# A change to a kernel

A Trainium2 kernel in raw Bass. Each change is traced through the code before it is run; then its result is given, and at the end why.

## The inputs

From the reference program:

~~~python
kernel_name = 'mk_xattn_seq_d2_seqx_r4_4d7997'
~~~

The reference program's inputs, by name, type and shape:

~~~text
x: float32 [64, 128, 256]
ctx_1024: float32 [64, 128, 256]
L0_xattn_ln_q_g: float32 [256]
L0_xattn_ln_q_b: float32 [256]
L0_xattn_ln_k_g: float32 [256]
L0_xattn_ln_k_b: float32 [256]
L0_xattn_ln_v_g: float32 [256]
L0_xattn_ln_v_b: float32 [256]
L0_xattn_Wq: float32 [16, 64, 256]
L0_xattn_Wk: float32 [16, 64, 256]
L0_xattn_Wv: float32 [16, 64, 256]
L0_xattn_fc_w: float32 [256, 1024]
L0_xattn_fc_b: float32 [256]
L0_xattn_rel_bias: float32 [1023]
L0_xattn_ln2_g: float32 [256]
L0_xattn_ln2_b: float32 [256]
L0_xattn_W1: float32 [1024, 256]
L0_xattn_b1: float32 [1024]
L0_xattn_W2: float32 [256, 1024]
L0_xattn_b2: float32 [256]
L1_xattn_Wq: float32 [256, 256]
L1_xattn_bq: float32 [256]
L1_xattn_Wk: float32 [256, 16]
L1_xattn_bk: float32 [16]
L1_xattn_Wv: float32 [256, 16]
L1_xattn_bv: float32 [16]
L1_xattn_Wo: float32 [256, 256]
L1_xattn_bo: float32 [256]
L1_xattn_Wg: float32 [512, 256]
L1_xattn_bg: float32 [256]
L1_xattn_rms_w: float32 [256]
~~~

## The kernel

This version passes the check below. Parts that the changes do not touch are left out, as marked.

~~~python
from contextlib import ExitStack
import numpy as np
import concourse.bass as bass
from concourse import mybir
F32 = mybir.dt.float32
F32R = mybir.dt.float32r
ALU = mybir.AluOpType
ACT = mybir.ActivationFunctionType
P = 128
HI, LO = 0, 1
BANKS, BANK = 8, 512
class Bank:
    tile, giver = None, None
    def __getitem__(self, key):
        return self.tile[key]
    def give(self, token):
        self.giver = token
class Step:
    def __init__(self, engine, name, value, by, work, after, place):
        self.engine, self.name, self.value, self.by, self.work = engine, name, value, by, work
        self.after, self.place = after, place
class Steps:
    ENGINES = ("sync", "tensor", "vector", "scalar", "gpsimd")
    TABLE = {"gelu": "gelu", "exps0": "exp", "exps1": "exp", "tanh": "exp"}
    LENGTH = dict(
        x_turned=0.43, c_turned=0.43, rawc_turned=0.43, h_turned=0.43, x2_turned=0.43, proj_qk=1.31, proj_v=1.31,
        proj_kv1=1.2, proj_q1=1.75, scores=1.0, scores1=0.45, probs0_turned=0.43, probs1_turned=0.43, pv=1.0,
        pv1=1.0, fc=1.35, w1=1.35, w2=1.45, out_mm=2.6, center=0.43,
score_max0=0.85, score_max1=0.85, neg_max0=0.08, neg_max1=0.08, sum_inv0=0.1, sum_inv1=0.1, k_out=0.8, v_out=0.6, probs0_out_v=0.6, probs1_out_v=0.6, o_lo=0.6, x_lo=0.6, c_lo=0.6, h_lo=0.6,
        hid_hi=0.6, hid_lo=1.15, o1_out=0.33, k1_out=0.25, ag=0.6, gate=0.15, x_hat=0.4, x1=0.6, x2=0.6,
        ln0_stats=0.6, ln2_stats=0.3, x_norm=0.33, c_norm=0.33, h_norm=0.33, kblock_lo=1.05, q1_lo=1.6,
# ... lines 32 to 38 stand in the diff
    ISSUE = 0.1
    def __init__(self, nc, ctx, tiles):
        self.nc, self.ctx, self.tiles = nc, ctx, tiles
        self.sem, self.count, self.engine_of = {}, {}, {}
        self.steps = []
        self.queue = {e: [] for e in self.ENGINES}
        self.place = 0.0
    def step(self, engine, name, work, after=(), by=1):
        if name not in self.sem:
            self.sem[name] = self.ctx.enter_context(self.nc.semaphore(name))
            self.count[name], self.engine_of[name] = 0, engine
        assert self.engine_of[name] == engine
        self.count[name] += by
        after = [token for token in after if token is not None]
        self.steps.append(Step(engine, name, self.count[name], by, work, after, self.place))
        return name, self.count[name]
    def order(self):
# ... lines 56 to 63 left out
        free = [(0.0, i, None) for i in range(len(self.tiles))]
# ... lines 65 to 78 left out
        while left:
# ... lines 80 to 100 left out
            for t in s.after:
                if not isinstance(t, Bank):
                    waits.append(t)
                elif t.tile is None:
# ... lines 105 to 107 left out
                    if last_reader is not None:
                        waits.append(last_reader)
            if token in freed_by:
                free.append((ends[token] + self.HANDOVER, freed_by[token].index, token))
            self.queue[s.engine].append((s, waits))
        self.clock = clock
    def load(self, name, work, after=()):
        return self.step("sync", name, work, after, by=16)
    def replay(self, engine, eng):
        passed = {}
        for s, waits in self.queue[engine]:
            for name, value in waits:
                if passed.get(name, 0) < value:
                    passed[name] = value
                    eng.wait_ge(self.sem[name], value)
            s.work(eng).then_inc(self.sem[s.name], s.by)
def two_block_xattn(nc, t):
    NBATCH, SEQ, D = t["x"].shape
    GROUP = 2
    NG = NBATCH // GROUP
    KD = D // P
    TOK = GROUP * SEQ
    F = t["wq_t"].shape[1]
    H0 = 16
    HS = F // H0
    NC_F = F // P
    QUAD = BANK // SEQ
    NQ = H0 // QUAD
    QC = QUAD * HS // P
    QW = QUAD * HS
    H1 = 16
    HD = D // H1
    HPC = P // HD
# ... lines 141 to 147 left out
    with ExitStack() as ctx:
        S = Steps(nc, ctx, [ctx.enter_context(nc.psum_tensor(f"bank{i}", [P, BANK], F32)) for i in range(BANKS)])
        step, load = S.step, S.load
        def sb(name, shape, dt=F32):
            return ctx.enter_context(nc.sbuf_tensor(name, shape, dt))
        wq = sb("wq", [P, 2, KD, F], F32R)
        wk = sb("wk", [P, 2, KD, F], F32R)
        wv = sb("wv", [P, 2, KD, F], F32R)
        wfc = sb("wfc", [P, 2, NC_F, D], F32R)
# ... lines 157 to 168 stand in the diff
        winb = sb("winb", [P, SEQ])
        block_of = sb("block_of", [P, HPC])
        head_of = sb("head_of", [P, QUAD])
        ones = sb("ones", [P, P])
        half_exp = sb("half_exp", [P, 4])
# ... lines 174 to 188 stand in the diff
        normed = sb("normed", [P, NT, D])
        stats = sb("stats", [P, 4, 6])
        moments = sb("moments", [P, 4, 2])
        rstd = sb("rstd", [P, 4])
        stats2 = sb("stats2", [P, GROUP, 6])
        moments2 = sb("moments2", [P, GROUP, 2])
        rstd2 = sb("rstd2", [P, GROUP])
        xT = sb("xT", [P, 2, KD, TOK], F32R)
        cT = sb("cT", [P, 2, KD, TOK], F32R)
        hT = sb("hT", [P, 2, KD, TOK], F32R)
        rawcT = sb("rawcT", [P, KD, TOK])
# ... lines 200 to 203 left out
        NS = 4
        soft = sb("soft", [P, NS, QUAD, SEQ])
        softT = sb("softT", [P, NS, QUAD, SEQ])
# ... lines 207 to 211 left out
        HH = NC_F // 2
        hid = sb("hid", [P, HH, TOK])
        hidS = sb("hidS", [P, 2, HH, TOK], F32R)
        x2T = sb("x2T", [P, KD, TOK])
        UW = QUAD * HD
# ... lines 217 to 229 left out
        sumsq = sb("sumsq", [P, 1])
        rrms = sb("rrms", [P, 1])
        def f32(ap):
            return ap.bitcast(F32)
        def mm3(pe, out, stat, mov, first, last, **kw):
# ... lines 235 to 263 stand in the diff
            pool.memset(ident[:], 0.0)
            pool.memset(center[:], -1.0 / SEQ)
            pool.memset(winb[:], 0.0)
            pool.memset(block_of[:], 1.0)
            return pool.memset(vpad[:], 0.0)
        filled = step("gpsimd", "filled", pool_consts)
        def pool_select(pool):
# ... lines 271 to 276 left out
            return pool.affine_select(out=block_of[:], in_=block_of[:], compare_op=ALU.is_ge, fill=0.0, base=0,
                                      pattern=[[-HD, HPC]], channel_multiplier=1)
        selected = step("gpsimd", "selected", pool_select, [filled])
        def pool_select2(pool):
            pool.affine_select(out=winb[:], in_=winb[:], compare_op=ALU.is_ge, fill=MASKED,
                               base=WINDOW_HALF, pattern=[[-1, SEQ]], channel_multiplier=1)
            return pool.affine_select(out=block_of[:], in_=block_of[:], compare_op=ALU.is_ge, fill=0.0,
                                      base=HD - 1, pattern=[[HD, HPC]], channel_multiplier=-1)
# ... lines 285 to 344 stand in the diff
        col_read = [None, None]
# ... lines 346 to 364 stand in the diff
                for k in range(KD):
# ... lines 366 to 372 stand in the diff
        bank = Bank()
# ... lines 374 to 395 stand in the diff
                for i, src in enumerate(sources):
                    last = v.bn_stats(st[:, i, :], src)
                return last
            a = step("vector", f"{tag}_stats", bn, after)
            def aggregate(v):
# ... lines 401 to 430 left out
        def fetch(g):
            s = g % 2
            done["x", (g,)] = load(f"load_x{s}", lambda sp: sp.dma_start(
                X[:, s, :, :], t["x"][g * GROUP:(g + 1) * GROUP].rearrange("b t d -> t b d")), [of("x1", g - 2)])
            done["c", (g,)] = load("load_c", lambda sp: sp.dma_start(
                C[:], t["ctx"][g * GROUP:(g + 1) * GROUP].rearrange("b t d -> t b d")),
                [of("c_norm", g - 1), of("rawc_turned", g - 1)])
        def front_stats(g):
            s = g % 2
            done["ln", (g,)] = layernorm_stats(
                "ln0", [X[:, s, b, :] for b in range(GROUP)] + [C[:, b, :] for b in range(GROUP)],
                stats, moments, rstd, [of("x", g), of("c", g), of("x_norm", g - 1), of("c_norm", g - 1)])
        def front_norm(g, which):
            name = "xc"[which]
            pieces, tokens = [], []
            for b in range(GROUP):
                src = X[:, g % 2, b, :] if which == 0 else C[:, b, :]
                slot, token = normalise(name, src, moments, rstd, which * GROUP + b, [of("ln", g)])
                pieces.append(slot)
                tokens.append(token)
            done[name + "_norm", (g,)] = tokens[-1]
            state[name, g] = pieces
        def front_turn(g, which):
            name, dst = "xc"[which], (xT, cT)[which]
            pieces = state.pop((name, g))
            bank, turned = to_feature_major(name, [normed[:, s, :] for s in pieces], [of(name + "_norm", g)])
# ... lines 457 to 459 left out
            lo = split_out(name, bank, lambda part: dst[:, part, :, :].rearrange("p k n -> p (k n)"), turned, readers)
            done[name + "T", (g,)] = lo
        def turn_raw(g):
            bank, turned = to_feature_major("rawc", [C[:, b, :] for b in range(GROUP)], [of("c", g)])
            done["rawc_turned", (g,)] = turned
            done["raw", (g,)] = step("scalar", "rawc_copy", lambda a: a.copy(
                rawcT[:].rearrange("p k n -> p (k n)"), bank[:]),
                                     [turned, of("proj_kv1", g - 1)])
            bank.give(done["raw", (g,)])
        def proj_kv1(g):
# ... lines 470 to 482 stand in the diff
            done["v1", (g,)] = step("vector", "k1_out", lambda v: v.tensor_tensor(
                v1[:, g % NK1, :, :], bank[:, TOK:TOK + GROUP * HD].rearrange("p (b e) -> p b e", b=GROUP),
                bv1[:].unsqueeze(1).broadcast_to([P, GROUP, HD]), ALU.add), [of("vpad", g - NK1, GROUP - 1)])
            bank.give(done["v1", (g,)])
        def proj_qk(g, Q):
            s = Q % 2
            for w, src, dst, bias, name in ((wq, xT, qT, bq, "q"), (wk, cT, kT, bk, "k")):
                bank = Bank()
                def mms(pe, w=w, src=src, bank=bank):
                    for c in range(QC):
                        cols = slice((Q * QC + c) * P, (Q * QC + c + 1) * P)
                        for k in range(KD):
# ... lines 495 to 501 stand in the diff
                        for c in range(QC):
                            i = Q * QC + c
# ... lines 504 to 510 stand in the diff
                            i = Q * QC + c
# ... lines 512 to 518 stand in the diff
        def prev_quad(g, Q):
            n = g * NQ + Q - 2
            return n // NQ, n % NQ
        def last_unit(g, Q):
            return g, 2 * Q + 1
        def proj_v(g, Q):
            s = Q % 2
            bank = Bank()
            def mms(pe):
                for b in range(GROUP):
                    for k in range(KD):
# ... lines 530 to 536 stand in the diff
        def biased_max(bank, bias_tile, scale, scored, slot):
            def add_max(v):
                for h in range(QUAD):
# ... lines 540 to 546 stand in the diff
        def exponentials(key):
            slot, scale, m = state[key]
            def exps(a):
                for h in range(QUAD):
                    last = a.activation(soft[:, slot, h, :], soft[:, slot, h, :], ACT.Exp,
                                        bias=neg_max[:, slot, h:h + 1], scale=scale,
                                        accum_out=row_sum[:, slot, h:h + 1])
                return last
            state[key] = (slot, step("scalar", "exps" + key[0][1], exps, [m]))
        def divide(key):
            slot, e = state[key]
            r = step("vector", "sum_inv" + key[0][1], lambda v: v.reciprocal(inv_sum[:, slot, :], row_sum[:, slot, :]), [e])
            state[key] = (slot, step("gpsimd", "norm_" + key[0], lambda p: p.tensor_tensor(
                soft[:, slot, :, :], soft[:, slot, :, :],
                inv_sum[:, slot, :].unsqueeze(2).broadcast_to([P, QUAD, SEQ]), ALU.mult), [e, r]))
        def turn_probs(block, slot, normed_token, on_scalar):
            bank = Bank()
            def transposes(pe):
                for h in range(QUAD):
# ... lines 566 to 577 stand in the diff
        def tiles(m):
            return m // 2, m % 2 * HS, [(c, b) for c in range(QC) for b in range(GROUP)]
        def scores(g, m):
            Q, r, which = tiles(m)
            s = Q % 2
            bank = Bank()
            def mms(pe):
                for h, (c, b) in enumerate(which):
# ... lines 586 to 588 left out
            mm = done["scores", (g, m)] = step("tensor", "scores", mms, [of("q", g, Q), of("k", g, Q), bank])
# ... lines 590 to 594 left out
        def pv0(g, Q):
            s = Q % 2
            bank = Bank()
            units = [(slot, token, r) for slot, token, r in
                     (state.pop(("a0", g, m)) + (tiles(m)[1],) for m in (2 * Q, 2 * Q + 1))]
            def mms(pe):
                for h, (c, b) in enumerate(tiles(2 * Q)[2]):
                    col = (b * QC + c) * SEQ
                    for slot, _, r in units:
                        last = pe.matmul(bank[r:r + HS, col:col + SEQ], V[:, s, b, c * P + r:c * P + r + HS],
                                         softT[:, slot, h, :], start=True, stop=True)
# ... lines 606 to 612 stand in the diff
            if Q == 0:
                state["fc"] = Bank()
            bank = state["fc"]
            token = state["oT"]
            def mms(pe):
                for b in range(GROUP):
                    for c in range(QC):
                        last = mm3(pe, bank[:, b * D:(b + 1) * D], lambda part: OT[:, part, b, c, :],
# ... lines 621 to 627 stand in the diff
            bank = state["fc"]
            xb = step("gpsimd", "x_plus_fcb", lambda p: p.tensor_tensor(
                X[:, s, :, :], X[:, s, :, :], fcb[:].unsqueeze(1).broadcast_to([P, GROUP, D]), ALU.add),
# ... lines 631 to 637 stand in the diff
            for b in range(GROUP):
                slot, token = normalise("h", xs[:, b, :], moments2, rstd2, b, [rs])
                pieces.append(slot)
                tokens.append(token)
            done["x1b", (g,)] = step("gpsimd", "x1_plus_b2", lambda p: p.tensor_tensor(
                xs, xs, b2[:].unsqueeze(1).broadcast_to([P, GROUP, D]), ALU.add), [tokens[-1], consts])
            state["h", g] = (pieces, tokens)
        def turn_h(g):
            pieces, tokens = state.pop(("h", g))
            bank, turned = to_feature_major("h", [normed[:, s, :] for s in pieces], tokens)
            for s in pieces:
                scratch_free[s] = turned
            lo = split_out("h", bank, lambda part: hT[:, part, :, :].rearrange("p k n -> p (k n)"), turned, [of("w1", g - 1, 1)])
            done["hT", (g,)] = lo
        def mlp_in(g, half, pair):
            bank = Bank()
            first = half * HH + pair * 2
            def mms(pe):
                for c in range(2):
                    for k in range(KD):
                        last = mm3(pe, bank[:, c * TOK:(c + 1) * TOK],
# ... lines 659 to 671 stand in the diff
            flat = hid[:].rearrange("p c n -> p (c n)")
            act = step("scalar", "gelu", lambda a: a.activation(flat, flat, ACT.Gelu), [state["hid"]])
            hi = step("vector", "hid_hi", lambda v: v.tensor_copy(
                hidS[:, HI, :, :].rearrange("p c n -> p (c n)"), flat), [act, state.get("w2_read")])
            lo = step("vector", "hid_lo", lambda v: v.tensor_tensor(
                hidS[:, LO, :, :].rearrange("p c n -> p (c n)"), flat,
                f32(hidS[:, HI, :, :]).rearrange("p c n -> p (c n)"), ALU.subtract), [hi, act])
            state["hid_read"] = lo
            state["hidS"] = lo
        def mlp_out(g, half, b):
            if half == 0 and b == 0:
                state["w2"] = Bank()
            bank = state["w2"]
            def mms(pe):
                for c in range(HH):
                    last = mm3(pe, bank[:, b * D:(b + 1) * D], lambda part: hidS[:, part, c, b * SEQ:(b + 1) * SEQ],
# ... lines 688 to 694 stand in the diff
            x2 = done["x2", (g,)] = step("vector", "x2", lambda v: v.tensor_tensor(flat, bank[:], flat, ALU.add),
                                         [state["w2_read"], of("x1b", g)])
            bank.give(x2)
        def turn_x2(g):
            bank, turned = to_feature_major("x2", [x1[:, g % 2, b, :] for b in range(GROUP)], [of("x2", g)])
            token = done["x2T", (g,)] = step("scalar", "x2_out", lambda a: a.copy(
                x2T[:].rearrange("p k n -> p (k n)"), bank[:]),
                                             [turned, of("out_mm", g - 1, GROUP - 1)])
            bank.give(token)
        def proj_q1(g):
            bank = Bank()
            def mms(pe):
# ... lines 707 to 711 left out
            mm = step("tensor", "proj_q1", mms, [of("x2T", g), bank, consts])
            halves = [(u, u // 2, slice(u % 2 * UW, u % 2 * UW + UW), slice((1 - u % 2) * UW, (2 - u % 2) * UW))
                      for u in range(NU1)]
            free = of("scores1", g - 1, GROUP - 1, NU1 - 1)
            def hi(a):
# ... lines 717 to 747 left out
        def scores1(g, b, u):
            bank = Bank()
            rows, cols = slice(u % 2 * UW, u % 2 * UW + UW), slice(b * SEQ, (b + 1) * SEQ)
            def mms(pe):
                pe.matmul(bank[:], qS[rows, u, cols], kblock[rows, LO, :, :], start=True, stop=False)
                return pe.matmul(bank[:], qS[:, u, cols], kblock[:, HI, :, :], start=False, stop=True)
            mm = done["scores1", (g, b, u)] = step("tensor", "scores1", mms, [of("q1", g), of("kblock", g, b), bank])
# ... lines 755 to 759 left out
        def pv1(g, b, c):
            if c == 0:
                state["o1"] = Bank()
            bank = state["o1"]
            units = [(slot, token, i * UW) for i, (slot, token) in
                     enumerate(state.pop(("a1", g, b, 2 * c + i)) for i in range(2))]
            def mms(pe):
                for h in range(QUAD):
                    for slot, _, r in units:
                        last = pe.matmul(bank[r:r + UW, c * SEQ:(c + 1) * SEQ], vpad[:, h * UW:(h + 1) * UW],
                                         softT[:, slot, h, :], start=(h == 0), stop=(h == QUAD - 1))
                return last
# ... lines 772 to 778 stand in the diff
                    o1T[:].rearrange("p c n -> p (c n)"), bank[:, 0:KD * SEQ]), [mm, of("out_mm", pg, pb)])
                bank.give(token)
        def out_mm(g, b):
            bank = Bank()
            def mms(pe):
                pe.matmul(bank[:], o1T[:, 0, :], wog[:, 0, :], start=True, stop=False)
                for k in range(KD):
# ... lines 786 to 792 stand in the diff
            bank.give(a0)
            th = step("scalar", "tanh", lambda a: a.activation(gate[:], ag[:, D:2 * D], ACT.Tanh, scale=0.5),
                      [a0, of("mix1", pg, pb)])
            df = step("gpsimd", "mix", lambda p: p.tensor_tensor(ag[:, 0:D], ag[:, 0:D], x1[:, g % 2, b, :], ALU.subtract),
                      [a0, of("mix2", pg, pb)])
            g1 = step("vector", "gate", lambda v: v.tensor_scalar(gate[:], gate[:], 0.5, 0.5, ALU.mult, ALU.add), [th])
            g2 = step("gpsimd", "mix", lambda p: p.tensor_tensor(gate[:], gate[:], ag[:, D:2 * D], ALU.mult), [g1])
            m1 = done["mix1", (g, b)] = step("gpsimd", "mix", lambda p: p.tensor_tensor(
                ag[:, 0:D], ag[:, 0:D], gate[:], ALU.mult), [g2, df])
# ... lines 802 to 825 left out
        work = []
        def spread(start, span, pieces):
            work.extend((start + i * span / len(pieces), piece) for i, piece in enumerate(pieces))
# ... lines 829 to 874 left out
        def block1_pieces(g):
            pieces = [lambda: (spread_k(g, 0), spread_v(g, 0)), lambda: turn_x2(g), lambda: proj_q1(g)]
            units = [(b, u) for b in range(GROUP) for u in range(NU1)]
            for n in range(len(units) + 4):
                if n < len(units):
# ... lines 880 to 882 left out
                    if u == NU1 - 1 and b + 1 < GROUP:
                        pieces.append(lambda b=b: spread_k(g, b + 1))
                if n % 2 == 1 and 0 <= n - 3 < len(units):
                    b, u = units[n - 3]
                    pieces.append(lambda b=b, u=u: pv1(g, b, u // 2))
                    if u // 2 == KD - 1 and b + 1 < GROUP:
                        pieces.append(lambda b=b: spread_v(g, b + 1))
                if 1 <= n and n - 1 < len(units):
                    b, u = units[n - 1]
                    pieces.append(lambda b=b, u=u: turn1(g, b, u))
                if 4 <= n and units[n - 4][1] == NU1 - 1:
# ... lines 894 to 900 stand in the diff
            spread(n, 1.0, attention_pieces(n))
        for g in range(NG):
            start = (g + 1) * UNITS + 3.0
            spread(start, MLP_SPAN, mlp_pieces(g))
            spread(start + MLP_SPAN, BLOCK1_SPAN, block1_pieces(g))
        for S.place, piece in sorted(work, key=lambda w: w[0]):
            piece()
        S.order()
        name, value = done["stored", (NBATCH - 1,)]
        fin = [(S.sem[name], value)]
        block = ctx.enter_context(nc.Block())
        @block.sync
        def _(eng):
            S.replay("sync", eng)
            for sem, value in fin:
                eng.wait_ge(sem, value)
        @block.tensor
        def _(eng):
            S.replay("tensor", eng)
        @block.vector
        def _(eng):
            S.replay("vector", eng)
        @block.scalar
        def _(eng):
            S.replay("scalar", eng)
        @block.gpsimd
        def _(eng):
            S.replay("gpsimd", eng)
def kernel(x, ctx_1024, **w):
    import concourse.bacc as bacc
    from concourse.bass_utils import run_bass_kernel_spmd
    D = x.shape[2]
    T = x.shape[1]
    a = {k.replace("L0_xattn_", "0").replace("L1_xattn_", "1"): v for k, v in w.items()}
    rel = a["0rel_bias"]
# ... lines 936 to 951 stand in the diff
    for name, v in arrays.items():
        v = np.ascontiguousarray(v)
        ins[f"in_{name}"] = v
        tensors[name] = nc.dram_tensor(f"in_{name}", v.shape, mybir.dt.from_np(v.dtype), kind="ExternalInput").ap()
    tensors["out"] = nc.dram_tensor("out_0", x.shape, F32, kind="ExternalOutput").ap()
# ... lines 957 to 959 left out
~~~

## The check

Each version is built for the chip and then run in the instruction-level simulator with its race detector on. The run must end, and the outputs must be finite and agree with the reference within bounds. A version can fail by a data race, a semaphore race, a deadlock, NaN or inf, wrong values, a read of memory that it has not written, or a refusal by the build. The simulator fills memory that was never written with NaN and refuses most reads of bytes that still belong to an earlier tile.

## Change 1, to the kernel above

~~~diff
--- before.py
+++ after.py
@@ -32,7 +32,8 @@
         exps0=1.7, exps1=1.7, q_out=0.72, probs0_out_s=0.48, probs1_out_s=0.48, o_hi=0.48, x_hi=0.48, c_hi=0.48, h_hi=0.48, hid_out=0.72, gelu=2.25,
         q1_out=1.43, x2_out=0.48, rawc_copy=0.48, tanh=0.31, square=0.4, y_out=0.26,
         norm_a0=1.0, norm_a1=1.0, kblock=1.0, vpad=0.33, mix=0.69, rrms=0.46, ln0_rstd=0.96, ln2_rstd=0.63,
-        x_plus_fcb=1.23, x1_plus_b2=1.23, load_x0=2.5, load_x1=2.5, load_c=2.5, store=2.5)
+        x_plus_fcb=1.23, x1_plus_b2=1.23, raw0=5.0, raw1=5.0, raw2=5.0, raw3=5.0, raw4=5.0, consts=14.0, cols_in=2.2, bias_mm=3.3, folded=0.85, wo_wg=0.85, bcol_made=0.2, bias=0.1, filled=1.6, selected=1.0,
+        w_hi=1.0, w_lo=1.2, load_x0=2.5, load_x1=2.5, load_c=2.5, store=2.5)
     TABLE_LOAD = 1.3
     HANDOVER = 0.15
     PATIENCE = 0.1
@@ -157,12 +158,19 @@
         w1 = sb("w1", [P, 2, KD, F], F32R)
         w2 = sb("w2", [P, 2, NC_F, D], F32R)
         wq1 = sb("wq1", [P, KD, D])
-        wkv1 = sb("wkv1", [P, 2, KD, HD])
-        wk1 = sb("wk1", [P, KD, P])
+        wkv1 = sb("wkv1", [P, KD, P + HD])
         wog = sb("wog", [P, KD, 2 * D])
         wgx = sb("wgx", [P, KD, D])
-        gains = sb("gains", [P, 3 + 1, KD])
-        shifts = sb("shifts", [P, 3 + 1, KD])
+        NORMS = 4
+        cols = sb("cols", [P, t["cols"].shape[1]])
+        at = iter(np.cumsum([0] + 2 * NORMS * [KD] + [NC_F, KD, KD, 1]).tolist())
+        first = [next(at) for _ in range(2 * NORMS + 5)]
+        gains = [cols[:, first[i]:first[i + 1]] for i in range(NORMS)]
+        shifts = [cols[:, first[NORMS + i]:first[NORMS + i + 1]] for i in range(NORMS)]
+        b1, bq1, bo_col, bk1 = (cols[:, first[2 * NORMS + i]:first[2 * NORMS + i + 1]] for i in range(4))
+        rows = sb("rows", [P, 5 * D + HD])
+        fcb, b2, bog, rmsw, bv1 = (rows[:, i:j] for i, j in (
+            (0, D), (D, 2 * D), (2 * D, 4 * D), (4 * D, 5 * D), (5 * D, 5 * D + HD)))
         ident = sb("ident", [P, P])
         center = sb("center", [P, P])
         relb = sb("relb", [P, SEQ])
@@ -174,15 +182,6 @@
         bq = sb("bq", [P, NC_F])
         bk = sb("bk", [P, NC_F])
         bv = sb("bv", [P, NC_F])
-        b1 = sb("b1", [P, NC_F])
-        bq1 = sb("bq1", [P, KD])
-        bk1 = sb("bk1", [P, 1])
-        bo_col = sb("bo_col", [P, KD])
-        fcb = sb("fcb", [P, D])
-        b2 = sb("b2", [P, D])
-        bog = sb("bog", [P, 2 * D])
-        bv1 = sb("bv1", [P, HD])
-        rmsw = sb("rmsw", [P, D])
         X = sb("X", [P, 2, GROUP, D])
         C = sb("C", [P, GROUP, D])
         NT = 4
@@ -235,29 +234,18 @@
             pe.matmul(out, stat(LO), mov(HI), start=first, stop=False, **kw)
             pe.matmul(out, stat(HI), mov(LO), start=False, stop=False, **kw)
             return pe.matmul(out, stat(HI), mov(HI), start=False, stop=last, **kw)
-        def bcast(ap):
-            return ap.partition_broadcast(P)
-        small = []
-        for i, n in enumerate(("ln_q", "ln_k", "ln_v", "ln2")):
-            small.append((gains[:, i, :], t[n + "_g"]))
-            small.append((shifts[:, i, :], t[n + "_b"]))
-        small += [(relb[:], t["rel"]), (fcb[:], bcast(t["fc_b"])), (b2[:], bcast(t["b2"])),
-                  (b1[:], t["b1"]), (bq1[:], t["bq1"]), (bo_col[:], t["bo_col"]),
-                  (bog[:, 0:D], bcast(t["bo"])), (bog[:, D:2 * D], bcast(t["bg"])),
-                  (bv1[:], bcast(t["bv1"])), (rmsw[:], bcast(t["rms_w"])),
-                  (wq1[:], t["wq1"].rearrange("(k p) n -> p k n", p=P)),
-                  (wkv1[:, 0, :, :], t["wk1"].rearrange("(k p) n -> p k n", p=P)),
-                  (wkv1[:, 1, :, :], t["wv1"].rearrange("(k p) n -> p k n", p=P)),
-                  (wog[:, :, 0:D], t["wo"].rearrange("(k p) n -> p k n", p=P)),
-                  (wgx[:], t["wg"][D:2 * D, :].rearrange("(k p) n -> p k n", p=P))]
-        small += [(bk1[HD * j:HD * (j + 1), :], t["bk1"].rearrange("(p o) -> p o", o=1)) for j in range(HPC)]
-        def load_small(sp):
-            for dst, src in small[:-1]:
-                sp.dma_start(dst, src).then_inc(S.sem["consts"], 16)
-            return sp.dma_start(*small[-1])
-        S.sem["consts"] = ctx.enter_context(nc.semaphore("consts"))
-        S.count["consts"], S.engine_of["consts"] = 16 * (len(small) - 1), "sync"
-        consts = load("consts", load_small)
+        LOADS, SETUP = -90.0, -80.0
+        S.place = -100.0
+        cols_in = load("cols_in", lambda sp: sp.dma_start(cols[:], t["cols"]))
+        def by_chunk(ap):
+            return ap.rearrange("(k p) n -> p k n", p=P)
+        consts = None
+        for dst, src in ((relb[:], t["rel"]), (rows[:], t["rows"].partition_broadcast(P)),
+                         (wkv1[:], by_chunk(t["wkv1"])), (wq1[:], by_chunk(t["wq1"])),
+                         (wog[:, :, 0:D], by_chunk(t["wo"])), (wgx[:], by_chunk(t["wg"][D:2 * D, :]))):
+            S.place = LOADS + 1.0
+            consts = load("consts", lambda sp, dst=dst, src=src: sp.dma_start(dst, src))
+        S.place = SETUP
         def pool_consts(pool):
             pool.memset(half_exp[:], -0.5)
             pool.memset(ones[:], 1.0)
@@ -285,60 +273,63 @@
         masks = step("gpsimd", "selected", pool_select2, [selected])
         heads_made = step("gpsimd", "selected", lambda p: p.tensor_tensor(
             head_of[:], block_of[:, 0:QUAD], block_of[:, QUAD:2 * QUAD], ALU.add), [masks])
-        stage = [hid[:].rearrange("p a b -> p (a b)"), softT[:, 0:2, :, :].rearrange("p i j n -> p (i j n)")]
-        stage_free = [None, None]
-        HALF = KD * F // 2
-        bias_done = {}
-        def prepare(n, name, src, dst, gain, bias_cols):
-            slot = prepare.count % 2
-            prepare.count += 1
+        stage = [buf.rearrange("p i n -> p (i n)") for buf in (
+            soft[:, 0:2, :, :].rearrange("p s i n -> p (s i) n"), softT[:, 0:2, :, :].rearrange("p s i n -> p (s i) n"),
+            hid[:], softT[:, 2:4, :, :].rearrange("p s i n -> p (s i) n"),
+            soft[:, 2:4, :, :].rearrange("p s i n -> p (s i) n"))]
+        SOFT0, SOFTT0, HID, SOFTT1, SOFT1 = range(5)
+        stage_free, stage_used = [None] * 5, [None] * 5
+        bias_done, split = {}, {}
+        def prepare(name, slot, src, dst, gain=None, shift=None, out_bank=None, n=0):
             buf = stage[slot]
+            use, S.place = S.place, LOADS
             raw = load(f"raw{slot}", lambda sp: sp.dma_start(
                 buf if len(src.shape) == 2 else buf.rearrange("p (c n) -> p c n", c=src.shape[1]), src),
-                [stage_free[slot]])
-            used = None
-            if bias_cols is not None:
-                shift, out_bank = bias_cols
+                [stage_free[slot], stage_used[slot]])
+            used, S.place = None, use
+            if gain is None:
+                hi = step("scalar", "w_hi", lambda a: a.copy(dst(HI), buf), [raw])
+                lo = step("vector", "w_lo", lambda v: v.tensor_tensor(
+                    dst(LO), buf, f32(dst(HI)), ALU.subtract), [raw, hi])
+            else:
                 def bias_mm(pe):
                     for c in range(NC_F):
-                        last = pe.matmul(out_bank[:, c:c + 1], buf[:, c * P:(c + 1) * P], shifts[:, shift, n:n + 1],
+                        last = pe.matmul(out_bank[:, c:c + 1], buf[:, c * P:(c + 1) * P], shift,
                                          start=(n == 0 and c == 0), stop=(n == KD - 1), skip_group_check=True)
                     return last
-                used = step("tensor", "bias_mm", bias_mm, [raw, consts, out_bank])
-                bias_done[name] = used
-            ready = raw
-            if gain is not None:
-                ready = step("vector", "scaled", lambda v: v.tensor_scalar(
-                    buf, buf, gains[:, gain, n:n + 1], None, ALU.mult), [raw, consts, used])
-            hi = step("scalar", "w_hi", lambda a: a.copy(dst(HI), buf), [ready])
-            lo = step("vector", "w_lo", lambda v: v.tensor_tensor(dst(LO), buf, f32(dst(HI)), ALU.subtract),
-                      [ready, hi])
-            stage_free[slot] = lo
-            return lo
-        prepare.count = 0
-        def half_k(w):
-            return lambda n: (lambda part: w[:, part, n, :])
-        def half_c(w):
+                used = bias_done[name] = step("tensor", "bias_mm", bias_mm, [raw, cols_in, out_bank])
+                hi = step("scalar", "w_hi", lambda a: a.activation(
+                    dst(HI), buf, ACT.Identity, scale=gain), [raw, cols_in])
+                lo = step("vector", "w_lo", lambda v: v.scalar_tensor_tensor(
+                    dst(LO), buf, gain, f32(dst(HI)), ALU.mult, ALU.subtract), [raw, cols_in, hi])
+            stage_free[slot], stage_used[slot] = lo, used
+            split[name] = lo
+        def from_norm(name, i, w, src, bias, slots):
+            bank = Bank()
+            for n in range(KD):
+                prepare(name, slots[n], t[src][n * P:(n + 1) * P, :], lambda part, n=n: w[:, part, n, :],
+                        gains[i][:, n:n + 1], shifts[i][:, n:n + 1], bank, n)
+            if name == "w1":
+                made = step("vector", "bias", lambda v: v.tensor_tensor(
+                    bias[:], bank[:, 0:NC_F], bias[:], ALU.add), [bias_done[name], cols_in])
+            else:
+                made = step("vector", "bias", lambda v: v.tensor_copy(bias[:], bank[:, 0:NC_F]), [bias_done[name]])
+            bank.give(made)
+            bias_done[name] = made
+        def plain(name, w, src, slots):
             half = NC_F // 2
-            return lambda n: (lambda part: w[:, part, n * half:(n + 1) * half, :].rearrange("p c n -> p (c n)"))
-        for name, w, idx, src, bias in (("q", wq, 0, "wq_t", bq), ("k", wk, 1, "wk_t", bk), ("v", wv, 2, "wv_t", bv),
-                                        ("1", w1, 3, "w1_t", b1)):
-            bank = Bank()
-            for n in range(KD):
-                prepare(n, name, t[src][n * P:(n + 1) * P, :], half_k(w)(n), idx, (idx, bank))
-            if name == "1":
-                done = step("vector", "bias", lambda v, bank=bank: v.tensor_tensor(
-                    b1[:], bank[:, 0:NC_F], b1[:], ALU.add), [bias_done[name], consts])
-            else:
-                done = step("vector", "bias", lambda v, bank=bank, bias=bias: v.tensor_copy(
-                    bias[:], bank[:, 0:NC_F]), [bias_done[name]])
-            bank.give(done)
-            bias_done[name] = done
-        for w, src in ((wfc, "fc_t"), (w2, "w2_t")):
             for n in range(2):
-                rows = F // 2
-                weights = prepare(n, src, t[src][n * rows:(n + 1) * rows, :].rearrange("(c p) n -> p c n", p=P),
-                                  half_c(w)(n), None, None)
+                prepare(name, slots[n], t[src][n * half * P:(n + 1) * half * P, :].rearrange("(c p) n -> p c n", p=P),
+                        lambda part, n=n: w[:, part, n * half:(n + 1) * half, :].rearrange("p c n -> p (c n)"))
+        from_norm("wq", 0, wq, "wq_t", bq, (SOFT0, SOFTT0))
+        from_norm("wk", 1, wk, "wk_t", bk, (HID, SOFTT1))
+        from_norm("wv", 2, wv, "wv_t", bv, (SOFT1, SOFT0))
+        LOADS, S.place = LOADS + 2.0, 0.5
+        plain("wfc", wfc, "fc_t", (SOFTT0, HID))
+        S.place = 6.0
+        from_norm("w1", 3, w1, "w1_t", b1, (SOFTT1, SOFT1))
+        plain("w2", w2, "w2_t", (HID, SOFTT1))
+        S.place = 4.0
         bcol = x1[:, 0, :, 0:P]
         bank = Bank()
         token = None
@@ -346,19 +337,20 @@
         for c in range(NC_F):
             made = step("vector", "bcol_made", lambda v, c=c: v.tensor_scalar(
                 bcol[:, c % 2, :], ones[:], bv[:, c:c + 1], None, ALU.mult),
-                [filled, bias_done["v"], col_read[c % 2]])
+                [filled, bias_done["wv"], col_read[c % 2]])
             def fold(pe, c=c, bank=bank):
                 pe.matmul(bank[:, 0:D], bcol[:, c % 2, :], f32(wfc[:, HI, c, :]), start=(c == 0), stop=False)
                 return pe.matmul(bank[:, 0:D], bcol[:, c % 2, :], f32(wfc[:, LO, c, :]), start=False,
                                  stop=(c == NC_F - 1))
-            col_read[c % 2] = token = step("tensor", "bias_mm", fold, [made, weights, bank])
+            col_read[c % 2] = token = step("tensor", "folded", fold, [made, split["wfc"], bank])
         fcb_ready = step("vector", "bias", lambda v, bank=bank: v.tensor_tensor(
             fcb[:], bank[:, 0:D], fcb[:], ALU.add), [token, consts])
         bank.give(fcb_ready)
-        wo_t, wga = stage[0][:, 0:KD * D], stage[1][:, 0:KD * D]
-        got = [load(f"raw{i}", lambda sp, dst=dst, src=src: sp.dma_start(
-            dst.rearrange("p (k n) -> p k n", k=KD), src.rearrange("(k p) n -> p k n", p=P)), [stage_free[i]])
-            for i, (dst, src) in enumerate(((wo_t, t["wo_t"]), (wga, t["wg"][0:D, :])))]
+        S.place = 7.0
+        wo_t, wga = stage[SOFT1][:, 0:KD * D], stage[SOFT1][:, KD * D:2 * KD * D]
+        got = [load(f"raw{SOFT1}", lambda sp, dst=dst, src=src: sp.dma_start(
+            dst.rearrange("p (k n) -> p k n", k=KD), by_chunk(src)), [stage_free[SOFT1], stage_used[SOFT1]])
+            for dst, src in ((wo_t, t["wo_t"]), (wga, t["wg"][0:D, :]))]
         for i in range(KD):
             bank = Bank()
             def wo_wg(pe, i=i, bank=bank):
@@ -366,7 +358,7 @@
                     last = pe.matmul(bank[:, 0:D], wo_t[:, k * D + i * P:k * D + (i + 1) * P],
                                      wga[:, k * D:(k + 1) * D], start=(k == 0), stop=(k == KD - 1))
                 return last
-            token = step("tensor", "bias_mm", wo_wg, got + [bank])
+            token = step("tensor", "wo_wg", wo_wg, got + [bank])
             done = step("vector", "bias", lambda v, i=i, bank=bank: v.tensor_copy(
                 wog[:, i, D:2 * D], bank[:, 0:D]), [token])
             bank.give(done)
@@ -374,22 +366,21 @@
         for k in range(KD):
             made = step("vector", "bcol_made", lambda v, k=k: v.tensor_scalar(
                 bcol[:, k % 2, :], ones[:], bo_col[:, k:k + 1], None, ALU.mult), [col_read[k % 2], consts])
-            token = step("tensor", "bias_mm", lambda pe, k=k, bank=bank: pe.matmul(
+            token = step("tensor", "folded", lambda pe, k=k, bank=bank: pe.matmul(
                 bank[:, 0:D], bcol[:, k % 2, :], wga[:, k * D:(k + 1) * D], start=(k == 0), stop=(k == KD - 1)),
                 [made, bank] + got)
         ready = step("vector", "bias", lambda v, bank=bank: v.tensor_tensor(
             bog[:, D:2 * D], bank[:, 0:D], bog[:, D:2 * D], ALU.add), [token, consts])
+        wog_ready = done
         bank.give(ready)
-        hid_free, softT_read = token, token
-        setup = step("vector", "bias", lambda v: v.tensor_copy(
-            wk1[:].rearrange("p k (j e) -> p k j e", j=HPC),
-            wkv1[:, 0, :, :].unsqueeze(2).broadcast_to([P, KD, HPC, HD])), [consts])
+        stage_free[SOFT1], stage_used[SOFT1] = token, None
         done = {}
         def of(stage, *index):
             return None if index[0] < 0 else done[stage, index]
         scratch_free = [None] * NT
         scratch_at = [0]
-        soft_free, softT_free = [None] * NS, [softT_read] * NS
+        soft_free = [[stage_free[i], stage_used[i]] for i in (SOFT0, SOFT0, SOFT1, SOFT1)]
+        softT_free = [[stage_free[i], stage_used[i]] for i in (SOFTT0, SOFTT0, SOFTT1, SOFTT1)]
         def layernorm_stats(tag, sources, st, mo, rs, after):
             n = len(sources)
             def bn(v):
@@ -470,13 +461,13 @@
             bank = Bank()
             def proj(pe):
                 for k in range(KD):
-                    pe.matmul(bank[:, 0:TOK], wk1[:, k, :], rawcT[:, k, :], start=(k == 0), stop=(k == KD - 1))
+                    pe.matmul(bank[:, 0:TOK], wkv1[:, k, 0:P], rawcT[:, k, :], start=(k == 0), stop=(k == KD - 1))
                 for b in range(GROUP):
                     for k in range(KD):
                         last = pe.matmul(bank[:, TOK + b * HD:TOK + (b + 1) * HD], rawcT[:, k, b * SEQ:(b + 1) * SEQ],
-                                         wkv1[:, 1, k, :], start=(k == 0), stop=(k == KD - 1))
-                return last
-            mm = done["proj_kv1", (g,)] = step("tensor", "proj_kv1", proj, [of("raw", g), bank, setup, consts])
+                                         wkv1[:, k, P:P + HD], start=(k == 0), stop=(k == KD - 1))
+                return last
+            mm = done["proj_kv1", (g,)] = step("tensor", "proj_kv1", proj, [of("raw", g), bank, consts])
             step("vector", "k1_out", lambda v: v.tensor_scalar(
                 k1T[:, g % NK1, :], bank[:, 0:TOK], bk1[:, 0:1], None, ALU.add),
                 [mm, of("kblock", g - NK1, GROUP - 1)])
@@ -495,7 +486,7 @@
                             last = mm3(pe, bank[:, c * TOK:(c + 1) * TOK], lambda part: w[:, part, k, cols],
                                        lambda part: src[:, part, k, :], k == 0, k == KD - 1)
                     return last
-                mm = step("tensor", "proj_qk", mms, [of("xT", g), of("cT", g), bank, weights])
+                mm = step("tensor", "proj_qk", mms, [of("xT", g), of("cT", g), bank, split["wq"], split["wk"]])
                 free = of("scores", *last_unit(*prev_quad(g, Q)))
                 if name == "q":
                     def out(a, bank=bank):
@@ -504,7 +495,7 @@
                             last = a.activation(qT[:, s, c, :], bank[:, c * TOK:(c + 1) * TOK], ACT.Identity,
                                                 bias=bq[:, i:i + 1])
                         return last
-                    token = step("scalar", "q_out", out, [mm, free, bias_done["q"]])
+                    token = step("scalar", "q_out", out, [mm, free, bias_done["wq"]])
                 else:
                     def out(v, bank=bank):
                         for c in range(QC):
@@ -512,7 +503,7 @@
                             last = v.tensor_scalar(kT[:, s, c, :], bank[:, c * TOK:(c + 1) * TOK], bk[:, i:i + 1],
                                                    None, ALU.add)
                         return last
-                    token = step("vector", "k_out", out, [mm, free])
+                    token = step("vector", "k_out", out, [mm, free, bias_done["wk"]])
                 bank.give(token)
                 done[name, (g, Q)] = token
             done["proj_qk", (g, Q)] = mm
@@ -530,7 +521,7 @@
                         last = mm3(pe, bank[:, b * QW:(b + 1) * QW], lambda part: cT[:, part, k, b * SEQ:(b + 1) * SEQ],
                                    lambda part: wv[:, part, k, Q * QW:(Q + 1) * QW], k == 0, k == KD - 1)
                 return last
-            mm = done["proj_v", (g, Q)] = step("tensor", "proj_v", mms, [of("cT", g), bank, weights])
+            mm = done["proj_v", (g, Q)] = step("tensor", "proj_v", mms, [of("cT", g), bank, split["wv"]])
             token = done["v", (g, Q)] = step("vector", "v_out", lambda v: v.tensor_copy(
                 V[:, s, :, :].rearrange("p b n -> p (b n)"), bank[:]), [mm, of("pv", *prev_quad(g, Q))])
             bank.give(token)
@@ -540,7 +531,7 @@
                     last = v.tensor_tensor_reduce(soft[:, slot, h, :], bank[:, h * SEQ:(h + 1) * SEQ], bias_tile[:],
                                                   1.0, LOWEST, ALU.add, ALU.max, row_max[:, slot, h:h + 1])
                 return last
-            m = step("vector", f"score_max{slot // 2}", add_max, [scored, soft_free[slot], consts, masks])
+            m = step("vector", f"score_max{slot // 2}", add_max, [scored, *soft_free[slot], consts, masks])
             bank.give(m)
             return step("vector", f"neg_max{slot // 2}", lambda v: v.tensor_scalar(
                 neg_max[:, slot, :], row_max[:, slot, :], -scale, None, ALU.mult), [m])
@@ -566,12 +557,12 @@
                     last = pe.transpose(bank[:, h * SEQ:(h + 1) * SEQ], soft[:, slot, h, :], ident[:])
                 return last
             turned = step("tensor", f"probs{block}_turned", transposes, [normed_token, bank])
-            soft_free[slot] = turned
+            soft_free[slot] = [turned]
             dst = softT[:, slot, :, :].rearrange("p h n -> p (h n)")
             if on_scalar:
-                token = step("scalar", f"probs{block}_out_s", lambda a: a.copy(dst, bank[:]), [turned, softT_free[slot]])
+                token = step("scalar", f"probs{block}_out_s", lambda a: a.copy(dst, bank[:]), [turned, *softT_free[slot]])
             else:
-                token = step("vector", f"probs{block}_out_v", lambda v: v.tensor_copy(dst, bank[:]), [turned, softT_free[slot]])
+                token = step("vector", f"probs{block}_out_v", lambda v: v.tensor_copy(dst, bank[:]), [turned, *softT_free[slot]])
             bank.give(token)
             return token
         state = {}
@@ -606,7 +597,7 @@
                 return last
             mm = done["pv", (g, Q)] = step("tensor", "pv", mms, [units[0][1], units[1][1], of("v", g, Q), bank])
             for slot, _, _ in units:
-                softT_free[slot] = mm
+                softT_free[slot] = [mm]
             dst = lambda part: OT[:, part, :, :, :].rearrange("p b c n -> p (b c n)")
             state["oT"] = split_out("o", bank, dst, mm, [state.get("fc_read")])
         def fc(g, Q):
@@ -621,7 +612,7 @@
                                    lambda part: wfc[:, part, Q * QC + c, :], Q == 0 and b == 0 and c == 0,
                                    Q == NQ - 1 and c == QC - 1, skip_group_check=True)
                 return last
-            state["fc_read"] = step("tensor", "fc", mms, [token, bank, weights])
+            state["fc_read"] = step("tensor", "fc", mms, [token, bank, split["wfc"]])
         def finish_attention(g):
             s = g % 2
             xs = x1[:, s, :, :]
@@ -631,7 +622,7 @@
                 [of("x", g), of("x_norm", g), fcb_ready])
             x1_done = done["x1", (g,)] = step("vector", "x1", lambda v: v.tensor_tensor(
                 xs.rearrange("p b d -> p (b d)"), bank[:], X[:, s, :, :].rearrange("p b d -> p (b d)"), ALU.add),
-                [state["fc_read"], xb, of("x1_read", g - 2)])
+                [state["fc_read"], xb, of("x1_read", g - 2), ready])
             bank.give(x1_done)
             rs = layernorm_stats("ln2", [xs[:, b, :] for b in range(GROUP)], stats2, moments2, rstd2, [x1_done])
             pieces, tokens = [], []
@@ -659,13 +650,13 @@
                                    lambda part: w1[:, part, k, (first + c) * P:(first + c + 1) * P],
                                    lambda part: hT[:, part, k, :], k == 0, k == KD - 1)
                 return last
-            mm = done["w1", (g, half)] = step("tensor", "w1", mms, [of("hT", g), bank, weights])
+            mm = done["w1", (g, half)] = step("tensor", "w1", mms, [of("hT", g), bank, split["w1"]])
             def out(a):
                 for c in range(2):
                     last = a.activation(hid[:, pair * 2 + c, :], bank[:, c * TOK:(c + 1) * TOK], ACT.Identity,
                                         bias=b1[:, first + c:first + c + 1])
                 return last
-            token = step("scalar", "hid_out", out, [mm, state.get("hid_read", hid_free), bias_done["1"]])
+            token = step("scalar", "hid_out", out, [mm, state.get("hid_read", stage_free[HID]), bias_done["w1"]])
             bank.give(token)
             state["hid"] = token
         def gelu(g, half):
@@ -688,7 +679,7 @@
                                lambda part: w2[:, part, half * HH + c, :], half == 0 and b == 0 and c == 0,
                                half == 1 and c == HH - 1, skip_group_check=True)
                 return last
-            state["w2_read"] = step("tensor", "w2", mms, [state["hidS"], bank, weights])
+            state["w2_read"] = step("tensor", "w2", mms, [state["hidS"], bank, split["w2"]])
         def block1_in(g):
             bank = state["w2"]
             flat = x1[:, g % 2, :, :].rearrange("p b d -> p (b d)")
@@ -772,7 +763,7 @@
             mm = done["pv1", (g, b, c)] = step("tensor", "pv1", mms,
                                                [units[0][1], units[1][1], of("vpad", g, b), bank])
             for slot, _, _ in units:
-                softT_free[slot] = mm
+                softT_free[slot] = [mm]
             if c == KD - 1:
                 pg, pb = before(g, b)
                 token = done["o1", (g, b)] = step("vector", "o1_out", lambda v: v.tensor_copy(
@@ -786,7 +777,7 @@
                     pe.matmul(bank[:, D:2 * D], x2T[:, k, b * SEQ:(b + 1) * SEQ], wgx[:, k, :],
                               start=False, stop=False, skip_group_check=True)
                 return pe.matmul(bank[:], o1T[:, 1, :], wog[:, 1, :], start=False, stop=True)
-            mm = done["out_mm", (g, b)] = step("tensor", "out_mm", mms, [of("o1", g, b), of("x2T", g), bank, setup])
+            mm = done["out_mm", (g, b)] = step("tensor", "out_mm", mms, [of("o1", g, b), of("x2T", g), bank, wog_ready, consts])
             pg, pb = before(g, b)
             a0 = step("vector", "ag", lambda v: v.tensor_tensor(ag[:], bank[:], bog[:], ALU.add),
                       [mm, of("mix1", pg, pb), ready])
@@ -894,7 +885,8 @@
                     b = units[n - 4][0]
                     pieces.append(lambda b=b: (out_mm(g, b), center_out(g, b)))
             return pieces
-        spread(-1.0, 1.0, [lambda: fetch(0), lambda: front_stats(0), lambda: front_norm(0, 0),
+        work.append((-95.0, lambda: fetch(0)))
+        spread(SETUP, 1.0, [lambda: front_stats(0), lambda: front_norm(0, 0),
                            lambda: front_norm(0, 1), lambda: front_turn(0, 0), lambda: front_turn(0, 1),
                            lambda: proj_qk(0, 0), lambda: proj_v(0, 0)])
         for n in range(NG * UNITS + 4):
@@ -936,16 +928,18 @@
     ntok = (rel.shape[0] + 1) // 2
     def columns(v):
         return v.reshape(-1, P).T
+    norms = ("0ln_q", "0ln_k", "0ln_v", "0ln2")
+    heads_in_chunk = P // a["1Wk"].shape[1]
     arrays = {
         "x": x, "ctx": ctx_1024,
         "wq_t": a["0Wq"].reshape(-1, D).T, "wk_t": a["0Wk"].reshape(-1, D).T, "wv_t": a["0Wv"].reshape(-1, D).T,
         "fc_t": a["0fc_w"].T, "w1_t": a["0W1"].T, "w2_t": a["0W2"].T,
-        "ln_q_g": columns(a["0ln_q_g"]), "ln_q_b": columns(a["0ln_q_b"]), "ln_k_g": columns(a["0ln_k_g"]), "ln_k_b": columns(a["0ln_k_b"]),
-        "ln_v_g": columns(a["0ln_v_g"]), "ln_v_b": columns(a["0ln_v_b"]), "ln2_g": columns(a["0ln2_g"]), "ln2_b": columns(a["0ln2_b"]),
-        "fc_b": a["0fc_b"], "b1": columns(a["0b1"]), "b2": a["0b2"],
         "rel": np.stack([rel[r + ntok - T:r + ntok][::-1] for r in range(T)]),
-        "wq1": a["1Wq"], "wk1": a["1Wk"], "wv1": a["1Wv"], "bq1": columns(a["1bq"]), "bk1": a["1bk"], "bv1": a["1bv"],
-        "wo": a["1Wo"], "wo_t": a["1Wo"].T, "bo": a["1bo"], "bo_col": columns(a["1bo"]), "wg": a["1Wg"], "bg": a["1bg"], "rms_w": a["1rms_w"],
+        "cols": np.concatenate([columns(a[n + "_g"]) for n in norms] + [columns(a[n + "_b"]) for n in norms] + [
+            columns(a["0b1"]), columns(a["1bq"]), columns(a["1bo"]), columns(np.tile(a["1bk"], heads_in_chunk))], axis=1),
+        "rows": np.concatenate([a["0fc_b"], a["0b2"], a["1bo"], a["1bg"], a["1rms_w"], a["1bv"]]),
+        "wkv1": np.concatenate([np.tile(a["1Wk"], (1, heads_in_chunk)), a["1Wv"]], axis=1),
+        "wq1": a["1Wq"], "wo": a["1Wo"], "wo_t": a["1Wo"].T, "wg": a["1Wg"],
     }
     nc = bacc.Bacc("TRN2", target_bir_lowering=False, num_devices=1)
     ins, tensors = {}, {}
~~~

### Trace

1. The hunks in order.
- LENGTH gains timing entries for raw0..raw4, consts, cols_in, bias_mm, folded, w_hi and w_lo.
- `wkv1` becomes [P, KD, P+HD] and `wk1` goes. `cols` and `rows` replace the small constant tiles.
- The small loads become `cols_in` (one DMA) and six separate `consts` loads.
- Staging goes from two buffers to five (SOFT0, SOFTT0, HID, SOFTT1, SOFT1), with semaphores raw0..raw4. Scaling in place goes; ScalarE and VectorE apply the gain instead.
- The folds of bv into fcb, and of wo with wg, are renamed. Both `wo_t` and `wga` now go into SOFT1.
- `soft_free` and `softT_free` become lists. The `weights` waits become `split[...]`, `setup` waits go, and `x1` also waits on `ready`.
- Host arrays are concatenated to match; the first fetch and front move to early places.

2. Shapes. D=256, KD=2, SEQ=128, F=1024, NC_F=8 and QUAD=4 fit the bank slices such as `bank[:, b * D:(b + 1) * D]`. `cols` is cut at cumsum of 0, eight 2s, then 8, 2, 2, 1: 13 edges, 29 columns, and `first` takes 2*4+5=13. The host order is gains, shifts, b1, bq, bo, tiled bk. With HD=16 the tiled bk has 8*16=128 values, one column. `rows` is fcb 256, b2 256, bo+bg 512, rms 256, bv1 16: the slices agree. `wkv1` has Wk tiled to 128 columns and then Wv, as `wkv1[:, k, 0:P]` and `wkv1[:, k, P:P + HD]` read it. Closed.

3. Stage sizes. Each stage is 2*4*128=1024 or 4*256=1024 floats. A norm half is [128, 1024]; a plain half is 4 chunks of 256. In SOFT1, `wo_t` takes 0:512 and `wga` 512:1024. All fit.

4. Does the new scaling compute the same? hi = round(gain*buf) by an Identity activation, lo = buf*gain - hi by `scalar_tensor_tensor`. The unscaled `buf` is what `bias_mm` multiplies by shift, as earlier, when it ran before the scaling. `lo` waits on raw, cols_in and hi. Both SBUF inputs start at partition 0. Legal and equal.

5. Stage reuse. A reload waits for `[stage_free[slot], stage_used[slot]]`: lo (which waited on hi) and `bias_mm`. First trip: wq n=0 in SOFT0, no wait. Middle: w1 n=0 in SOFTT1 waits for wk's lo and bias_mm. Last: w2 n=1 in SOFTT1 waits for w1's. Every reader of the old bytes is covered.

6. Are columns read before `cols_in` lands? `bias_mm`, `w_hi` and `w_lo` name it. `bo_col` is read under `[col_read[k % 2], consts]`; col_read comes from a fold behind bias_done["wv"], behind bias_mm, behind cols_in. b1 goes through bias_done["w1"]. bq1 comes after x2T, which follows hid_out. bk1 in `k1_out` follows proj_kv1 on TensorE, whose queue has already held the early bias_mm if the places are respected; TensorE completes matmuls in program order by the Trainium skill's TensorE page. This one relies on the scheduler's order, with no direct token.

7. The `consts` semaphore. Six loads add 16 each, with no wait between them. `consts` keeps only the last token, value 96, and every user is built after the loop. Only the full total is ever waited for, so no partial count matters.

8. Attention buffers. score_max waits `*soft_free[slot]`; slots 0,1 carry wv's lo and bias_mm, slots 2,3 the last `folded`. `wo_wg` also reads SOFT1, with block 1's first use far later. No gap is printed.

9. Semaphore raw4. SOFT1 is index 4. Its loads are wv n=0 (value 16), w1 n=1 (32), then
`got = [load(f"raw{SOFT1}", ..., [stage_free[SOFT1], stage_used[SOFT1]]) for dst, src in (...)]`
which gives tokens 48 and 64. The two DMAs wait on the same older tokens and not on each other, so sync issues both and both may be in flight. In the earlier code they used raw0 and raw1, separate semaphores.

10. Does any engine wait for the intermediate 48? `wo_wg` has `got + [bank]`; `order` does `waits.append(t)` for each token, and `replay` emits a wait whenever `passed.get(name, 0) < value`. With passed at most 32 the printed code emits `wait_ge(raw4, 48)` and then `wait_ge(raw4, 64)`. The Trainium skill's DMA page states that when two DMAs in flight share one semaphore, a wait for the first's count can be met by completions of the second, and that completion is not FIFO per issuing engine. So the wait for 48 can be met by either DMA's increments.

11. Does the later wait for 64 save it? It protects the data: the matmul starts only after both landed. The wait at 48 nevertheless stays ambiguous, and a check of waits against unordered increments sees just that. Elsewhere, `consts` apart, the loads are kept apart: load_x0 and load_x1 by slot, load_c behind its readers, raw0..raw3 behind stage_free.

12. Repeated names at non-monotone places: the w1 `bias` step (6.0) is created before the fcb one (4.0). Keeping same-name order lies in the omitted lines of `order`; nothing printed shows a break. Creation order is topological, so no cycle is visible.

13. Weighing. Values, shapes and staging hazards close. The remaining fault is on raw4, where two unordered 16-count DMAs meet a wait at 48, on every schedule in which both are issued together. The forecast is a semaphore race, with doubt only about omitted lines merging waits or the detector treating one queue's DMAs as ordered.

Verdict before the run: it fails with a semaphore race (chance of passing: 30 in 100).

### Result

The version failed with a semaphore race.

~~~text
SemaphoreRace: PE (I-800) waits for semaphore $112 raw4 >= 48, which can be met by SP (I-92) (incremented it to 48) and also by SP (I-93) (incremented it to 64): on hardware the wait may pass after either.
~~~

## Trying a fix

Steps 9 and 10 found this fault: I-92 and I-93 are the two `got` loads, reaching 48 and 64 on `raw4`, and PE's I-800 is the first `wo_wg`, made to wait at 48 by `got + [bank]`. Keeping only the last token, as `consts` does, leaves the full total as the only wait.

~~~diff
--- before.py
+++ after.py
@@ -351,5 +351,5 @@
         got = [load(f"raw{SOFT1}", lambda sp, dst=dst, src=src: sp.dma_start(
             dst.rearrange("p (k n) -> p k n", k=KD), by_chunk(src)), [stage_free[SOFT1], stage_used[SOFT1]])
-            for dst, src in ((wo_t, t["wo_t"]), (wga, t["wg"][0:D, :]))]
+            for dst, src in ((wo_t, t["wo_t"]), (wga, t["wg"][0:D, :]))][-1:]
         for i in range(KD):
             bank = Bank()
~~~

Both loads are still issued, and `raw4` reaches 64 only after both land, so `wo_wg` and `folded` see whole data. Earlier waits at 32 precede both loads through `w_lo` and `bias_mm`. The other raw semaphores carry one load at a time. The risk is a second fault behind this one, most likely in left-out lines that the early front now meets, or in the order of `wo_wg` and `folded`. Chance of passing: 77 in 100.

The patched version passed the check.

The run confirms that dropping token 48 ends the race (not run on a chip). It gives up nothing: both loads may still overlap. By the printed code it only quiets the check, since the wait for 64 already held each reader until both loads had landed, with or without the wait for 48. "the only wait" is too wide, since `raw4` keeps its earlier waits at 16 and 32. That I-800 is the first `wo_wg` is likely, not shown: `folded` takes `got` too, and the choice lies in left-out lines. No printed place needs the same mend.

## Why change 1 failed

For a wait for at least a count, an increment that it did not count is safe if it is ordered after the wait or after the increments that the wait counted. The second load's increments are ordered after neither. The rule for two DMAs in flight on one semaphore is on the Trainium skill's DMA page.

Before the change, `raw0` and `raw1` kept these loads apart. By the printed code a chip would meet no harm: each reader also waited for the full total.

The trace in hindsight. Steps 9 and 10 decided it and hold. Step 11 rightly saw that 64 still protects the data. Recounted: 13 edges and 29 columns, six `consts` loads giving 96, stages of 1024 floats. Step 12 rested on left-out lines of `order`, and step 6 on the scheduler's order for `bk1`. The patched version leaves both places as they were, so its pass shows no fault there that the check finds. The doubt in step 13 whether left-out lines merge the waits is settled by the message, which shows the wait for 48.

To carry over. When two loads share one semaphore, look for any wait on the first load's count, and check whether the second load is ordered after that wait or after the first load's completion; if it is ordered after neither, only a wait for the full total is unambiguous.
